# A change to a kernel

A Trainium2 kernel in raw Bass for eight cores. Each change is traced through the code before it is run; then its result is given, and at the end why.

## The inputs

From the reference program:

~~~python
kernel_name = 'mk_early_fusion_d1_tok_img4096_r4_9874d1'
~~~

The reference program's inputs, by name, type and shape, before any split over the cores:

~~~text
x: float32 [16, 128, 64, 2]
txt: float32 [16, 128, 1024]
L0_tok_log_dt: float32 [128]
L0_tok_B: float32 [128, 64, 2]
L0_tok_inv_A_real: float32 [128, 64]
L0_tok_A_imag: float32 [128, 64]
L0_attn_Win: float32 [128, 1024]
L0_attn_bin: float32 [128]
L0_attn_ln1_w: float32 [4, 128]
L0_attn_ln1_b: float32 [4, 128]
L0_attn_phz_re: float32 [4, 128]
L0_attn_phz_im: float32 [4, 128]
L0_attn_lc_re: float32 [4, 128]
L0_attn_lc_im: float32 [4, 128]
L0_attn_sc_lin: float32 [4, 128]
L0_attn_ln2_w: float32 [4, 128]
L0_attn_ln2_b: float32 [4, 128]
L0_attn_W1: float32 [4, 512, 128]
L0_attn_b1: float32 [4, 512]
L0_attn_W2: float32 [4, 128, 512]
L0_attn_b2: float32 [4, 128]
L0_attn_lnl_w: float32 [128]
L0_attn_lnl_b: float32 [128]
L0_attn_Wout: float32 [1024, 128]
L0_attn_bout: float32 [1024]
L0_ffn_gate_w: float32 [8, 1024]
L0_ffn_base_w: float32 [1024, 1024]
L0_ffn_base_b: float32 [1024]
L0_ffn_lora_A: float32 [8, 16, 1024]
L0_ffn_lora_B: float32 [8, 1024, 16]
~~~

## The kernel

This version passes the check below. Parts that the changes do not touch are left out, as marked.

~~~python
from contextlib import ExitStack
import numpy as np
import concourse.bass as bass
from concourse import mybir
F32 = mybir.dt.float32
F32R = mybir.dt.float32r
U32 = mybir.dt.uint32
ALU = mybir.AluOpType
ACT = mybir.ActivationFunctionType
AX = mybir.AxisListType
P = 128
CORES = 8
ALL_BATCH = 16
BATCH = ALL_BATCH // CORES
SEQ = 256
TOK = 128
VOC = 1024
KC = VOC // P
STATES = 64
DIM = 128
DFF = 512
FC = DFF // P
DEPTH = 4
EXPERTS = 8
RANK = 16
EPS = 1e-5
TILES = 2 * BATCH
# ... lines 28 to 38 left out
CA = BATCH * KC
POWERS = [P * a + NB * par for par in range(P // NB) for a in range(KC)]
# ... lines 41 to 48 left out
PI_IN = float(np.nextafter(np.float32(np.pi), np.float32(0)))
LN1_W, LN1_B, PHZ_RE, PHZ_IM, LC_RE, LC_IM, SC_LIN, LN2_W, LN2_B, B2, LNL_W, LNL_B = range(12)
N_VEC = 12
ER = EXPERTS * RANK
# ... lines 53 to 61 stand in the diff
WF_PIECE = N_WF // (LOADS * SPLITS)
assert WF_PIECE * LOADS * SPLITS == N_WF and WF_PIECE % 2 == 0
TILE_OF = [2 * b + 1 for b in range(BATCH)] + [2 * b for b in range(BATCH)]
assert BATCH == 2
# ... lines 66 to 71 left out
EARLY, EARLY_LAYERS = 8, 1
def double(eng, step, rot, products, layers, m, end):
    n_layers = layers.stop - layers.start
    while m < end:
        k = min(m, SEQ - 1 - m)
        here = lambda part: rot[:, part, layers, 1:1 + k]
        turn = lambda part: rot[:, part, layers, m:m + 1].to_broadcast([P, n_layers, k])
        part_of = lambda n: products[:, n, 0:n_layers * k].rearrange("p (l k) -> p l k", l=n_layers)
        step(*(eng.tensor_tensor(part_of(n), here(a), turn(b), ALU.mult)
               for n, (a, b) in enumerate(((0, 0), (1, 1), (0, 1), (1, 0)))))
        step(eng.tensor_tensor(rot[:, 0, layers, m + 1:m + 1 + k], part_of(0), part_of(1), ALU.subtract),
             eng.tensor_tensor(rot[:, 1, layers, m + 1:m + 1 + k], part_of(2), part_of(3), ALU.add))
        m *= 2
def double_one(eng, step, rot, products, l, m, end):
    while m < end:
        k = min(m, SEQ - 1 - m)
        here = lambda part: rot[:, part, l, 1:1 + k]
        turn = lambda part: rot[:, part, l, m:m + 1]
        step(*(eng.tensor_scalar(products[:, n, 0:k], here(1), turn(1 - n), None, ALU.mult) for n in range(2)))
        step(*(eng.scalar_tensor_tensor(rot[:, n, l, m + 1:m + 1 + k], here(0), turn(n), products[:, n, 0:k], ALU.mult, op)
               for n, op in enumerate((ALU.subtract, ALU.add))))
        m *= 2
def made(n, ring=RING):
    return n + (1 + ring)
def half(h):
    return slice(h * HALF, (h + 1) * HALF)
def half_made(n, h, ring=RING):
    return made(HALVES * n + h, HALVES * ring)
def free(n):
    return n + 1
def both_free(n):
    return HALVES * free(n)
def build(nc, log_dt, tok_a, tok_c, txt, win_n, bin_, vecs, b1, w1_t, w2_n, experts, row_bias, out):
    with ExitStack() as whole:
        def sb(ctx, name, shape, dt=F32):
            return ctx.enter_context(nc.sbuf_tensor(name, shape, dt))
        def psum(ctx, name, shape, dt=F32):
            return ctx.enter_context(nc.psum_tensor(name, shape, dt))
        def sem(ctx, name):
            return ctx.enter_context(nc.semaphore(name))
        hc = sb(whole, "hc", [P, BATCH, SEQ // P, DIM])
        row = sb(whole, "row", [P, TILES, VOC])
        ident = sb(whole, "ident", [P, P])
        center = sb(whole, "center", [P, P])
        center_sc = sb(whole, "center_sc", [P, DEPTH, P])
        minus_half = sb(whole, "minus_half", [P, 4])
        vec = sb(whole, "vec", [P, DEPTH, N_VEC])
        b1_sb = sb(whole, "b1_sb", [P, DEPTH, FC])
        w1 = sb(whole, "w1", [P, DEPTH, DFF])
        bin_row = sb(whole, "bin_row", [P, DIM])
        rot = sb(whole, "rot", [P, 2, DEPTH, SEQ])
        rotation_products = sb(whole, "rotation_products", [P, 4, P])
        rate = sb(whole, "rate", [P, DEPTH])
        kT = sb(whole, "kT", [P, CA, TOK])
        winc = sb(whole, "winc", [P, KC, DIM])
# ... lines 127 to 132 left out
        with ExitStack() as late:
            wf = sb(late, "wf", [P, 2, N_WF], F32R)
            layers_and_experts(nc, sb, psum, sem, experts, row_bias, row, hc, ident, center, center_sc, minus_half, vec, b1_sb,
                               w1, w2_raw, bin_row, rot, rotation_products, rate, state0, kT, winc, mv, wf, out)
def tokens_and_projection(nc, sb, psum, sem, log_dt, tok_a, tok_c, txt, win_n, bin_, vecs, b1, w1_t, w2_n,
                          hc, row, ident, center, center_sc, minus_half, vec, b1_sb, w1, w2_raw, bin_row, rot, rotation_products,
                          rate, state0, kT, winc, mv):
    with ExitStack() as ctx:
# ... lines 141 to 143 left out
        both = sb(ctx, "both", [P, 2, TOK, BATCH])
# ... lines 145 to 148 left out
        half = sb(ctx, "half", [P, DEPTH])
# ... lines 150 to 205 left out
        y2_made = sem(ctx, "y2_made")
# ... lines 207 to 242 left out
        def _(sp):
            sp.dma_start(ldt[:], log_dt.to_broadcast([P, TOK])).then_inc(par_in, 16)
            for part in (RE, IM):
                sp.dma_start(par[part], tok_a).then_inc(par_in, 16)
            sp.dma_start(vec[:], vecs).then_inc(vec_in, 16)
            for k in range(2):
                for part in (RE, IM):
                    sp.dma_start(c_in_sb[part, k], tok_c[k]).then_inc(c_in, 16)
            sp.dma_start(win[:], win_n).then_inc(win_in, 16)
            sp.dma_start(bin_sb[:], bin_).then_inc(win_in, 16)
            for b in range(BATCH):
                sp.dma_start(row[:, 2 * b + 1], txt[b]).then_inc(text_in[b], 16)
            sp.dma_start(b1_sb[:], b1).then_inc(ffn_in, 16)
            sp.dma_start(w1[:], w1_t).then_inc(ffn_in, 16)
            sp.dma_start(w2_raw[:], w2_n).then_inc(ffn_in, 16)
            sp.wait_ge(ffn_in, 48)
        @block.gpsimd
        def _(pool):
            count = [0]
            def step(*several):
                for ins in several:
                    count[0] += 1
                    ins.then_inc(pool_small, 1)
# ... lines 266 to 305 left out
            def expand_y(n):
# ... lines 307 to 310 left out
                pool.tensor_tensor(
                    y[:, n % RING_BLOCKS, 1], w_im[:, hs, NA:].unsqueeze(3).to_broadcast([P, H_BLOCK, NB1, NB0]),
                    n2[:, hs].unsqueeze(2).to_broadcast([P, H_BLOCK, NB1, NB0]), ALU.mult).then_inc(y2_made, 1)
# ... lines 314 to 326 left out
            pool.memset(half[:], 0.5).then_inc(consts, 1)
# ... lines 328 to 362 left out
        def _(dve):
            count = [0]
            def issue(ins):
                count[0] += 1
                ins.then_inc(dve_small, 1)
# ... lines 368 to 379 left out
            X, THETA, K, R, RHO, DT, EAR, T, OMT, EM1, E, S2, ER_, EI, PAR2, AR2, A2, Q, AR, TA = range(20)
# ... lines 381 to 411 left out
            dve.tensor_scalar(whole_turns, turns[:], ROUND, None, ALU.add).then_inc(rounded, 1)
# ... lines 413 to 417 left out
            dve.tensor_scalar(center[:], ident[:], -1.0 / DIM, None, ALU.add).then_inc(center_made, 1)
# ... lines 419 to 463 left out
            def expand(n):
# ... lines 465 to 480 left out
                dve.tensor_tensor(x[:, r], x_ps, x[:, r], ALU.add).then_inc(xs_made, 1)
# ... lines 482 to 492 left out
            def row_eps(at):
                dve.wait_ge(mv_made, at.stop)
                dve.tensor_scalar(var_eps[:, at], mv[:, at, 1], EPS, None, ALU.add).then_inc(ve_made, 1)
            def scale_items(i, of):
                dve.wait_ge(rstd_made, max(1, i - BATCH + 2))
                dve.scalar_tensor_tensor(place(hc, i), of, rstd[:, i:i + 1], bin_row[:], ALU.mult, ALU.add).then_inc(items_made, 1)
# ... lines 499 to 522 left out
        def _(act):
            X, THETA, K, R, RHO, DT, EAR, T, OMT, EM1, E, S2, ER_, EI = range(14)
# ... lines 525 to 530 left out
            act.activation(small[:, T], small[:, X], ACT.Tanh, scale=0.5).then_inc(act_small, 1)
# ... lines 532 to 534 left out
            def round_turns(q):
                act.wait_ge(turns_steps, q * TURN_STEPS + 1)
                act.wait_ge(dve_tables, TABLES * q)
                act.activation(whole_turns, turns[:], ACT.Copy, bias=ROUND).then_inc(rounded, 1)
            def sines(q):
# ... lines 540 to 544 left out
                def cosine(dst, part, at):
                    act.activation(dst, size_of_turn[part, :, at], ACT.Sin, scale=-TURN, bias=half_pi[part]).then_inc(trig_made, 1)
# ... lines 547 to 571 left out
            act.activation(winc[:].rearrange("p c d -> p (c d)"), win[:], ACT.Copy, scale=-1.0 / VOC, accum_out=win_mean[:]).then_inc(win_counted, 1)
            act.wait_ge(win_counted, 1)
            act.activation(win[:], win[:], ACT.Identity, bias=win_mean[:]).then_inc(win_centered, 1)
# ... lines 575 to 610 left out
        def _(pe):
            def expand(n):
# ... lines 613 to 616 left out
                pe.wait_ge(y2_made, n + 1)
# ... lines 618 to 632 left out
            def project(i):
# ... lines 634 to 639 left out
                for c in range(KC):
                    rows = xT[:, i, c] if i < BATCH else kT[:, (i - BATCH) * KC + c]
                    mm = pe.matmul(proj_bank[i], rows, winc[:, c], start=(c == 0), stop=(c == KC - 1))
                mm.then_inc(proj_done, 1)
            def center_weights():
                pe.wait_ge(center_made, 1)
                pe.wait_ge(win_centered, 1)
                for k, bank in enumerate(winc_bank):
                    for c in range(4):
                        at = slice((4 * k + c) * P, (4 * k + c + 1) * P)
                        mm = pe.matmul(bank[:, c], win[:, at], center[:], start=True, stop=True)
                    mm.then_inc(winc_done, 1)
# ... lines 652 to 654 left out
            def turn_text(k):
# ... lines 656 to 659 left out
                for c in range(4):
                    mm = pe.transpose(text_bank[k][:, c], row[:, 2 * b + 1, (4 * part + c) * P:(4 * part + c + 1) * P], ident[:])
# ... lines 662 to 665 left out
            center_weights()
# ... lines 667 to 675 left out
            for k in range(2):
                for c in range(4):
                    mm = pe.transpose(rows_bank[k][:, c], kT[:, 4 * k + c], ident[:])
                mm.then_inc(rows_turned, 1)
            project(BATCH)
def layers_and_experts(nc, sb, psum, sem, experts, row_bias, row, hc, ident, center, center_sc, minus_half, vec, b1_sb,
                       w1, w2_raw, bin_row, rot, rotation_products, rate, state0, kT, winc, mv, wf, out):
    with ExitStack() as ctx:
        def buf(name, shape, dt=F32):
# ... lines 685 to 693 stand in the diff
        xn = [buf(f"xn{n}", [P, CH, P]) for n in (1, 2)]
        w2c = buf("w2c", [P, DEPTH, FC, DIM])
# ... lines 696 to 701 stand in the diff
        y2 = buf("y2l", [P, SEQ])
        s = buf("s", [P, FC, SEQ])
        wf_raw = buf("wf_raw", [P, LOAD_RING - 1, SPLITS, WF_PIECE])
        bias = kT[:].rearrange("p a h -> p (a h)").rearrange("p (k v) -> p k v", k=2)
        late_stats = buf("late_stats", [P, HALVES, 6])
# ... lines 707 to 710 left out
        ag = buf("ag", [P, AG])
        z_hi = buf("z_hi", [P, RING, P], F32R)
        z_lo = buf("z_lo", [P, RING, P], F32R)
        r_stats = buf("r_stats", [P, HALVES, 6])
# ... lines 715 to 720 left out
        x_hi = buf("x_hi", [P, RING, VOC], F32R)
        x_lo = buf("x_lo", [P, RING, VOC], F32R)
# ... lines 723 to 734 left out
        banks = psum(ctx, "banks", [P, 8, 512])
        pair = lambda b: banks[:, b:b + 2].rearrange("p b v -> p (b v)")
        c_ps = [banks[:, b, 0:SEQ].rearrange("p (c d) -> p c d", c=CH) for b in (0, 3)]
        turned_y = banks[:, 1].rearrange("p (k l) -> p k l", k=2)
        gain = banks[:, 2].rearrange("p (k l) -> p k l", k=2)
        y = banks[:, 4, 0:SEQ]
        m_ps = [banks[:, 5 + j % 3, 0:SEQ] for j in range(FC)]
        low_ps = banks[:, 3, 0:P]
        level_ps = banks[:, 2, 0:1]
        ag_ps = banks[:, 0, 0:2 * AG].rearrange("p (k n) -> p k n", k=2)
        y_ps = pair(1)
        x_ps = pair(4)
# ... lines 747 to 756 stand in the diff
        late_rows_turned = sem(ctx, "late_rows_turned")
        late_rows_moved = sem(ctx, "late_rows_moved")
        late_counted = sem(ctx, "late_counted")
        late_aggregated = sem(ctx, "late_aggregated")
        late_ve_made = sem(ctx, "late_ve_made")
        late_rstd_made = sem(ctx, "late_rstd_made")
        late_projected = sem(ctx, "late_projected")
        late_items_made = sem(ctx, "late_items_made")
        weights_done = sem(ctx, "weights_done")
        weights_made = sem(ctx, "weights_made")
# ... lines 767 to 776 left out
        y2_made = sem(ctx, "y2l_made")
        m_done = sem(ctx, "m_done")
        s_made = sem(ctx, "s_made")
        load_in = [sem(ctx, f"load_in{r}") for r in range(LOAD_RING)]
        rot_steps = sem(ctx, "rot_steps")
        rot_dve_steps = sem(ctx, "rot_dve_steps")
        late_rotations = sem(ctx, "late_rotations")
        eps_made = sem(ctx, "eps_made")
        hi_made = sem(ctx, "hi_made")
        lo_made = sem(ctx, "lo_made")
        lo_dve_made = sem(ctx, "lo_dve_made")
        z_made = sem(ctx, "experts_z_made")
# ... lines 789 to 794 stand in the diff
        r_counted = sem(ctx, "experts_r_counted")
        r_aggregated = sem(ctx, "experts_r_aggregated")
        r_ve_made = sem(ctx, "experts_r_ve_made")
        r_rstd_made = sem(ctx, "experts_r_rstd_made")
        bias_counted = sem(ctx, "bias_counted")
        wout_counted = sem(ctx, "wout_counted")
# ... lines 801 to 819 left out
        result_made = sem(ctx, "experts_result_made")
        x_constants = sem(ctx, "experts_constants")
        x_waited = sem(ctx, "experts_waited")
# ... lines 823 to 829 stand in the diff
            return i % 2 == 0
        shared = w2_raw[:].rearrange("p l f -> p (l f)")[:, 0:SPLITS * WF_PIECE].rearrange("p (k w) -> p k w", k=SPLITS)
        def place_of(load):
            r = load % LOAD_RING
            return wf_raw[:, r] if r < LOAD_RING - 1 else shared
        def piece(n):
# ... lines 836 to 841 stand in the diff
        def carry(eng):
            eng.sem_inc(x_waited, 1)
        @block.sync
        def _(sp):
# ... lines 846 to 863 stand in the diff
            for t in range(TILES):
                for h in range(HALVES):
                    sp.wait_ge(result_made, half_made(t, h))
                    sp.dma_start(out[t // 2, (t % 2) * P:(t % 2 + 1) * P, half(h)], row[:, t, half(h)]).then_inc(stored, 16)
            sp.wait_ge(stored, 16 * TILES * HALVES)
        @block.gpsimd
        def _(pool):
# ... lines 871 to 877 left out
            def split_low(n):
                raw, at = piece(n)
                pool.wait_ge(hi_made, n + 1)
                pool.tensor_tensor(wf[:, 1, at], raw, wf[:, 0, at].bitcast(F32), ALU.subtract).then_inc(lo_made, 1)
# ... lines 882 to 887 stand in the diff
                pool.wait_ge(r_ve_made, t + 1)
                pool.tensor_tensor(r_rstd[:, t:t + 1], r_ve[:], minus_half[:, 0:1], ALU.pow).then_inc(r_rstd_made, 1)
            def row_bias(t):
                if t == 0:
                    pool.wait_ge(bias_in[1], 16)
                pool.wait_ge(row_level_made, t + 1)
                pool.tensor_tensor(row[:, t], row[:, t], bias[:, 1], ALU.add).then_inc(h2_b_made, 1)
            def slot(t, p, after):
                if t == 0:
                    biased_row(TILES - 1)
# ... lines 898 to 900 left out
            pool.memset(eps_part[:], (EPS / DIM) ** 0.5).then_inc(eps_made, 1)
            count = [0]
            def step(*several):
                for ins in several:
# ... lines 905 to 913 stand in the diff
                    row_rstd(0, one)
                if two is not None:
                    row_rstd(1, two)
                if not first_leads(i):
                    row_rstd(0, one)
                for n, (layers, have, want) in enumerate(late.get(i, [])):
                    double(pool, step, rot, rotation_products, layers, have, want)
# ... lines 921 to 937 stand in the diff
            biased_row(2)
            row_bias(0)
            slots(pool, slot)
        @block.vector
        def _(dve):
            count = [0]
            def step(*several):
                for ins in several:
                    count[0] += 1
                    ins.then_inc(rot_dve_steps, 1)
                dve.wait_ge(rot_dve_steps, count[0])
# ... lines 949 to 953 left out
            def split_low(n):
                raw, at = piece(n)
                dve.wait_ge(hi_made, n + 1)
                dve.tensor_tensor(wf[:, 1, at], raw, wf[:, 0, at].bitcast(F32), ALU.subtract).then_inc(lo_dve_made, 1)
# ... lines 958 to 961 left out
            def copy_second(u):
                dve.wait_ge(var_made[1], u + 1)
                dve.wait_ge(centered[1], u + 1)
                if u == 0:
                    dve.wait_ge(weights_made, 1)
                dve.tensor_tensor(hc[:, u % BATCH], c_ps[u % BATCH], b2_row[:, u // BATCH].unsqueeze(1).to_broadcast([P, CH, P]),
                                  ALU.add).then_inc(copied[1], 1)
            def late_row_stats():
                for h in range(HALVES):
                    dve.wait_ge(late_rows_turned, h + 1)
                    dve.bn_stats(late_stats[:, h], late_rows_ps[h]).then_inc(late_counted, 1)
            def late_row_moments():
                dve.wait_ge(late_counted, HALVES)
                dve.bn_aggr(late_mv, late_stats[:].rearrange("p a b -> p (a b)")).then_inc(late_aggregated, 1)
                dve.wait_ge(late_aggregated, 1)
                dve.tensor_scalar(late_ve[:], late_mv[:, 1:2], EPS, None, ALU.add).then_inc(late_ve_made, 1)
            def late_tokens():
                dve.wait_ge(late_projected, 1)
                dve.wait_ge(late_rstd_made, 1)
                dve.scalar_tensor_tensor(place(hc, LATE_TOKENS), late_proj_ps, late_rstd[:], bin_row[:], ALU.mult, ALU.add
                                         ).then_inc(late_items_made, 1)
            def gate_pick(t):
# ... lines 984 to 988 left out
                dve.tensor_tensor(ag[:], ag_ps[:, 0], ag[:], ALU.add).then_inc(ag_added, 1)
                dve.wait_ge(ag_added, made(t, 1))
                carry(dve)
                dve.max(top[:], ag[:, ER:AG]).then_inc(gate_steps, 1)
# ... lines 993 to 995 left out
                dve.max_index(top_at[:], top[:], ag[:, ER:AG]).then_inc(gate_steps, 1)
# ... lines 997 to 1001 left out
            def gate_weigh(t):
                g = t * GATE_STEPS
                dve.wait_ge(ratio_made, t + 1)
                dve.tensor_scalar(share[:, 0:1], ratio[:], -1.0, 1.0, ALU.mult, ALU.add).then_inc(gate_steps, 1)
                dve.tensor_scalar(share[:, 1:2], ratio[:], 1.0, None, ALU.add).then_inc(gate_steps, 1)
                dve.wait_ge(gate_steps, g + 7)
                dve.tensor_scalar(weight[:], picked[:, 0], share[:, 0:1], None, ALU.mult).then_inc(gate_steps, 1)
            def low_rank(t):
                g = t * GATE_STEPS
                dve.wait_ge(gate_steps, g + 9)
                dve.scalar_tensor_tensor(weight[:], picked[:, 1], share[:, 1:2], weight[:], ALU.mult, ALU.add).then_inc(weight_made, 1)
# ... lines 1013 to 1016 left out
            def finish(t, p):
                dve.wait_ge(h2_b_made, made(t))
                for h in range(HALVES):
                    dve.wait_ge(r_done, half_made(t, h, 1))
                    dve.scalar_tensor_tensor(row[:, t, half(h)], r_ps[:, half(h)], r_rstd[:, t:t + 1], row[:, t, half(h)],
                                             ALU.mult, ALU.add).then_inc(result_made, 1)
# ... lines 1023 to 1028 left out
            def wout_level():
                dve.wait_ge(wout_counted, 2)
                dve.tensor_tensor(wout_mean, sums[:, 1:2], sums[:, 2:3], ALU.add).then_inc(wout_mean_made, 1)
            def row_level(t):
                dve.wait_ge(level_done, t + 1)
                if t == 0:
                    dve.wait_ge(bias_counted, 1)
# ... lines 1036 to 1041 stand in the diff
                    dve.wait_ge(y_done, half_made(t, h, 1))
                    dve.scalar_tensor_tensor(row[:, t, half(h)], y_ps[:, half(h)], level[:, t:t + 1], row[:, t, half(h)],
                                             ALU.subtract, ALU.add).then_inc(h2_made, 1)
            def row_stats(t):
                for h in range(HALVES):
                    dve.wait_ge(h2_made, half_made(t, h, 1))
                    dve.bn_stats(r_stats[:, h], row[:, t, half(h)]).then_inc(r_counted, 1)
                dve.wait_ge(r_counted, HALVES * (t + 1))
# ... lines 1050 to 1053 left out
                dve.tensor_scalar(r_ve[:], r_mv[:, 1:2], EPS, None, ALU.add).then_inc(r_ve_made, 1)
            def row_low(t, p, hs=range(HALVES)):
                for h in hs:
                    dve.wait_ge(x_hi_made, half_made(t, h))
                    dve.tensor_tensor(x_lo[:, p, half(h)], x_ps[:, half(h)], x_hi[:, p, half(h)].bitcast(F32), ALU.subtract
# ... lines 1059 to 1062 left out
            def slot(t, p, after):
                gate_pick(t)
                gate_weigh(t)
                low_rank(t)
# ... lines 1067 to 1078 left out
            for l in range(EARLY_LAYERS):
                double_one(dve, step, rot, rotated, l, SEQ // 4, SEQ)
            for i in range(UNITS):
                one, two = halves(i)
                if first_leads(i):
                    if one >= BATCH:
                        copy_first(one)
                    normalize(0, one)
                if two is not None:
                    copy_second(two)
                    normalize(1, two)
                if not first_leads(i):
                    if one >= BATCH:
                        copy_first(one)
# ... lines 1093 to 1106 stand in the diff
                for part in range(2):
                    dve.wait_ge(turned_y_made, one + 1)
                    dve.tensor_tensor_scan(gain[:, part], rate[:, l:l + 1].to_broadcast([P, SEQ]), turned_y[:, part],
                                           state0[:, part, l:l + 1], ALU.mult, ALU.add).then_inc(gain_made, 1)
                if i == 0:
                    late_tokens()
                if one > 0:
                    dve.wait_ge(centered[1], one)
# ... lines 1115 to 1122 stand in the diff
            dve.sem_inc(x_lo_made, HALVES * RING)
            dve.sem_inc(result_made, HALVES * RING)
            dve.wait_ge(x_constants, 1)
            normalize(0, UNITS)
            copy_second(UNITS - 1)
            normalize(1, UNITS - 1)
# ... lines 1129 to 1138 left out
            normalize(0, UNITS + 1)
# ... lines 1140 to 1142 left out
        def _(act):
            def variance(k, u):
# ... lines 1145 to 1147 left out
                for c in range(CH):
                    ins = act.activation(squares[k][:, c], c_ps[u % BATCH][:, c], ACT.Square, scale=DIM ** -0.5,
                                         bias=eps_part[:], accum_out=var[k][:, c:c + 1])
                ins.then_inc(var_made[k], 1)
            def split_high(n):
                load, k = divmod(n, SPLITS)
                raw, at = piece(n)
                if k == 0:
                    act.wait_ge(load_in[load % LOAD_RING], 16 * (load // LOAD_RING + 1))
                act.activation(wf[:, 0, at], raw, ACT.Copy).then_inc(hi_made, 1)
            def move_weights(k):
                act.wait_ge(weights_done, k + 1)
                dst = b2_row[:] if k == 0 else w2c[:, k - 1]
                act.activation(dst, weights_ps[k], ACT.Copy).then_inc(weights_made, 1)
            def scaled_second(u):
                l = u // BATCH
                act.wait_ge(turned[1], u + 1)
                if u > 0:
                    act.wait_ge(m_done, FC * u)
                act.activation(y2[:], t_ps(1, u), ACT.Identity, bias=vec[:, l, LN2_B:LN2_B + 1],
                               scale=vec[:, l, LN2_W:LN2_W + 1]).then_inc(y2_made, 1)
            def hidden_silu(u):
                l = u // BATCH
                for j in range(FC):
                    act.wait_ge(m_done, FC * u + j + 1)
                    if u > 0:
                        act.wait_ge(centered[0], BATCH + u)
                    act.activation(s[:, j], m_ps[j], ACT.Silu, bias=b1_sb[:, l, j:j + 1]).then_inc(s_made, 1)
            def ahead_z(t):
                u = UNITS + t // 2
                act.wait_ge(turned[0], u + 1)
                act.wait_ge(centered[1], UNITS)
                if t >= RING:
                    act.wait_ge(z_lo_made, t - RING + 1)
                act.activation(z[:, t % RING], t_ps(0, u)[:, (t % 2) * P:(t % 2 + 1) * P], ACT.Identity, bias=vec[:, 0, LNL_B:LNL_B + 1],
# ... lines 1183 to 1188 left out
            def ahead_x(t, p):
                act.wait_ge(ag_base_done, free(t))
                for h in range(HALVES):
                    act.wait_ge(x_turned, half_made(t, h, 1))
# ... lines 1193 to 1207 stand in the diff
                act.wait_ge(x_turned, both_free(t + 1))
                act.wait_ge(r_counted, HALVES * (t + 1))
                act.activation(row[:, t], row[:, t], ACT.Identity, bias=level[:, t:t + 1]).then_inc(row_level_made, 1)
# ... lines 1211 to 1227 left out
            for i in range(UNITS):
                one, two = halves(i)
                if first_leads(i):
                    variance(0, one)
                if two is not None:
                    variance(1, two)
                if not first_leads(i):
                    variance(0, one)
                if i == 0:
                    for h in range(HALVES):
                        act.wait_ge(late_counted, h + 1)
# ... lines 1239 to 1248 stand in the diff
                act.wait_ge(turned[0], one + 1)
                if one > 0:
                    act.wait_ge(turned_y_made, one)
                act.activation(y, t_ps(0, one), ACT.Silu, bias=vec[:, l, LN1_B:LN1_B + 1],
                               scale=vec[:, l, LN1_W:LN1_W + 1]).then_inc(y_made, 1)
                if two is not None and first_leads(i):
                    scaled_second(two)
                if i == 0:
                    for k in range(3):
# ... lines 1258 to 1269 stand in the diff
            ahead_z(0)
            ahead_z_hi(0)
            scaled_second(UNITS - 1)
# ... lines 1273 to 1279 stand in the diff
            slots(act, slot)
        @block.tensor
        def _(pe):
            def keep_clock(n, bank):
                for _ in range(n):
                    pe.matmul(banks[:, bank, SEQ:SEQ + P], ident[:], ident[:], start=True, stop=True)
# ... lines 1286 to 1289 left out
            def state_before_mix(u):
                pe.wait_ge(xn_made[0], u + 1)
                if u >= BATCH:
                    pe.wait_ge(copied[0], u - BATCH + 1)
                add_state(u % BATCH, False)
            def center_mix(u):
                for part, conv in enumerate((conv_re, conv_im)):
                    pe.wait_ge(conv_made, 2 * u + part + 1)
                    for c in range(CH):
                        mm = pe.matmul(c_ps[u % BATCH][:, c], conv[:, c * P:(c + 1) * P], center_sc[:, u // BATCH], start=False,
                                       stop=(part == 1 and c == CH - 1))
# ... lines 1301 to 1306 stand in the diff
                mm.then_inc(turned[k], 1)
            def center_weights(k):
                if k < 2:
                    pe.wait_ge(late_rows_moved, k + 1)
                else:
                    pe.wait_ge(weights_made, k - 1)
                for c in range(FC):
# ... lines 1314 to 1325 stand in the diff
            def state_before_back(u):
                pe.wait_ge(xn_made[1], u + 1)
                pe.wait_ge(copied[1], u + 1)
                add_state(u % BATCH, False)
            def back(u, js=range(FC)):
                l = u // BATCH
                for j in js:
                    pe.wait_ge(s_made, FC * u + j + 1)
                    for c in range(CH):
                        mm = pe.matmul(c_ps[u % BATCH][:, c], s[:, j, c * P:(c + 1) * P], w2c[:, l, j], start=False,
                                       stop=(j == FC - 1 and c == CH - 1))
                if js[-1] == FC - 1:
                    mm.then_inc(centered[0], 1)
            late_kT = kT[:, KC:2 * KC]
            def late_turn():
                per = KC // HALVES
                for h in range(HALVES):
# ... lines 1343 to 1345 left out
            def late_project():
                for c in range(KC):
                    mm = pe.matmul(late_proj_ps, late_kT[:, c], winc[:, c], start=(c == 0), stop=(c == KC - 1))
                mm.then_inc(late_projected, 1)
            def wide(dst, x_hi_c, x_lo_c, at, start, stop, hs=range(HALVES), x_lo_at=None):
                for k, (x, lo) in enumerate(((x_hi_c, False), (x_hi_c, True), (x_lo_c, False))):
                    if k == 2 and x_lo_at is not None:
                        pe.wait_ge(x_lo_made, x_lo_at)
                    for h in hs:
                        w = wf[:, int(lo), at + h * HALF:at + (h + 1) * HALF]
                        mm = pe.matmul(dst[:, half(h)], x, w, start=(start and k == 0), stop=(stop and k == 2))
# ... lines 1357 to 1364 stand in the diff
                pe.matmul(level_ps, z[:, t % RING], wout_mean, start=True, stop=True).then_inc(level_done, 1)
                pe.wait_ge(z_lo_made, t + 1)
                for h in range(HALVES):
                    if h == HALVES - 1:
                        pe.wait_ge(level_made, t + 1)
                    wide(y_ps, z_hi[:, t % RING], z_lo[:, t % RING], WF_OUT, True, True, [h]).then_inc(y_done, 1)
            def turn_rows(t, hs=range(HALVES)):
                pe.wait_ge(x_lo_made, HALVES * (t + RING))
                for h in hs:
                    pe.wait_ge(h2_made, half_made(t, h, 1))
                    for c in range(h * KC // HALVES, (h + 1) * KC // HALVES):
                        mm = pe.transpose(x_ps[:, c * P:(c + 1) * P], row[:, t, c * P:(c + 1) * P], ident[:])
                    mm.then_inc(x_turned, 1)
            def low_and_gate(t, p):
                pe.wait_ge(ag_added, free(t))
                for c in range(KC):
                    if c % (KC // HALVES) == 0:
                        pe.wait_ge(x_lo_made, half_made(t, c // (KC // HALVES)))
                    cs = slice(c * P, (c + 1) * P)
                    w = wf[:, :, WF_AG + c * AG:WF_AG + (c + 1) * AG]
                    if c == 0:
                        pe.matmul(ag_ps, x_hi[:, p, cs], w, start=True, stop=False)
                    pe.matmul(ag_ps[:, 0], x_lo[:, p, cs], w[:, 0], start=False, stop=False)
                    if c > 0:
# ... lines 1389 to 1394 stand in the diff
                for c in chunks:
                    cs = slice(c * P, (c + 1) * P)
                    mm = wide(r_ps, x_hi[:, p, cs], x_lo[:, p, cs], WF_BASE + c * VOC, c == 0, False, hs,
                              half_made(t, 0) if c == 0 else None)
                    if c == KC - 1 and hs[-1] == HALVES - 1:
# ... lines 1400 to 1406 left out
            def low_output(t, h):
                pe.wait_ge(low_lo_made, made(t, 1))
                wide(r_ps, low_hi[:], low_lo[:], WF_B, False, True, [h]).then_inc(r_done, 1)
            def slot(t, p, after):
# ... lines 1411 to 1413 left out
                if t == 0:
                    low_and_gate(t, p)
                    turn_normal(0, UNITS + 1)
# ... lines 1417 to 1425 left out
                for h in range(HALVES):
                    base(t, p, [7], [h])
                    low_output(t, h)
            for i in range(UNITS):
                one, two = halves(i)
                if i == 0:
# ... lines 1432 to 1457 stand in the diff
                    pe.wait_ge(late_items_made, 1)
                    first_of(1)
                center_mix(one)
                if two is not None and first_leads(i):
                    back(two)
            for n in (ag_done, low_turned):
                pe.sem_inc(n, 1)
            for n in (y_done, x_turned, r_done):
                pe.sem_inc(n, HALVES)
            pe.sem_inc(ag_base_done, RING)
            keep_clock(6, 4)
            turn_normal(0, UNITS)
            turn_normal(1, UNITS - 1)
            state_before_back(UNITS - 1)
            output(0)
            hidden(UNITS - 1)
            turn_rows(0, [0])
            back(UNITS - 1)
# ... lines 1476 to 1478 left out
def kernel(x, txt, L0_tok_log_dt, L0_tok_B, L0_tok_inv_A_real, L0_tok_A_imag, L0_attn_Win, L0_attn_bin,
           L0_attn_ln1_w, L0_attn_ln1_b, L0_attn_phz_re, L0_attn_phz_im, L0_attn_lc_re, L0_attn_lc_im,
           L0_attn_sc_lin, L0_attn_ln2_w, L0_attn_ln2_b, L0_attn_W1, L0_attn_b1, L0_attn_W2, L0_attn_b2,
           L0_attn_lnl_w, L0_attn_lnl_b, L0_attn_Wout, L0_attn_bout, L0_ffn_gate_w, L0_ffn_base_w,
# ... lines 1483 to 1485 left out
    arr = np.asarray
    per_layer = [L0_attn_ln1_w, L0_attn_ln1_b, L0_attn_phz_re, L0_attn_phz_im, L0_attn_lc_re, L0_attn_lc_im,
                 L0_attn_sc_lin, L0_attn_ln2_w, L0_attn_ln2_b, L0_attn_b2]
    once = [np.broadcast_to(arr(v), (DEPTH, DIM)) for v in (L0_attn_lnl_w, L0_attn_lnl_b)]
    def chunked(w):
        w = arr(w)
        return w.reshape(-1, P, w.shape[-1]).transpose(1, 0, 2)
    low_rank = np.concatenate([arr(L0_ffn_lora_A).reshape(EXPERTS * RANK, VOC), arr(L0_ffn_gate_w)], axis=0)
    laid_out = {
        "log_dt": arr(L0_tok_log_dt).reshape(1, TOK),
        "tok_a": np.stack([arr(L0_tok_inv_A_real).T, arr(L0_tok_A_imag).T, arr(L0_tok_B)[..., 0].T,
                           arr(L0_tok_B)[..., 1].T], axis=1),
        "win_n": arr(L0_attn_Win),
        "bin_": arr(L0_attn_bin).reshape(DIM, 1),
        "vecs": np.stack([arr(v) for v in per_layer] + once).transpose(2, 1, 0),
        "b1": arr(L0_attn_b1).reshape(DEPTH, FC, P).transpose(2, 0, 1),
# ... lines 1502 to 1508 stand in the diff
    by_core = []
    for core in range(CORES):
        mine = slice(core * BATCH, (core + 1) * BATCH)
        by_core.append({**laid_out, "tok_c": arr(x)[mine].transpose(3, 2, 1, 0), "txt": arr(txt)[mine]})
# ... lines 1513 to 1516 left out
    args.append(nc.dram_tensor("out", (BATCH, SEQ, VOC), F32, kind="ExternalOutput").ap())
# ... lines 1518 to 1521 left out
~~~

## The check

Each version is built for the chip and then run in the instruction-level simulator with its race detector on. The run must end, and the outputs must be finite and agree with the reference within bounds. A version can fail by a data race, a semaphore race, a deadlock, NaN or inf, wrong values, a read of memory that it has not written, or a refusal by the build. The simulator fills memory that was never written with NaN and refuses most reads of bytes that still belong to an earlier tile.

## Change 1, to the kernel above

~~~diff
--- before.py
+++ after.py
@@ -53,9 +53,9 @@
 AG = ER + EXPERTS
 HALF = 512
 HALVES = VOC // HALF
-WF_BASE, WF_AG = 0, KC * VOC
-WF_OUT = WF_AG + KC * AG
-WF_B = WF_OUT + VOC
+WF_OUT, WF_BASE = 0, VOC
+WF_AG = WF_BASE + KC * VOC
+WF_B = WF_AG + KC * AG
 N_WF = WF_B + VOC
 LOADS, SPLITS = DEPTH * BATCH, 3
 LOAD_RING = 4
@@ -685,9 +685,7 @@
             return sb(ctx, name, shape, dt)
         CH = SEQ // P
         UNITS = DEPTH * BATCH
-        PIECES = LOADS * SPLITS
-        GROUP = 4
-        assert PIECES == GROUP * (UNITS - 2)
+        assert LOADS == UNITS
         squares = [buf(f"squares{n}", [P, CH, P]) for n in (1, 2)]
         var = [buf(f"var{n}", [P, CH]) for n in (1, 2)]
         rstd = [buf(f"l_rstd{n}", [P, CH]) for n in (1, 2)]
@@ -696,6 +694,7 @@
         b2_row = buf("b2_row", [P, DEPTH, DIM])
         conv_im = buf("conv_im", [P, SEQ])
         rotated = conv_im[:].rearrange("p (k m) -> p k m", k=2)
+        rotated_late = kT[:, KC:KC + 2]
         conv_re = buf("conv_re", [P, SEQ])
         warm = buf("layers_warm", [P, 1])
         eps_part = buf("eps_part", [P, 1])
@@ -747,10 +746,10 @@
         r_ps = pair(6)
         late_proj_ps = banks[:, 5, 0:P]
         late_rows_ps = [banks[:, b] for b in (6, 7)]
-        weights_ps = [banks[:, 6 + k % 2].rearrange("p (c d) -> p c d", d=DIM) for k in range(1 + DEPTH)]
+        weights_ps = [banks[:, b].rearrange("p (c d) -> p c d", d=DIM) for b in (6, 7, 6, 5, 6)]
         def t_ps(k, u):
             if u < UNITS - 1:
-                return banks[:, 1 if k else 2, 0:SEQ]
+                return banks[:, 7, SEQ:2 * SEQ] if k else banks[:, 2, 0:SEQ]
             if k:
                 return banks[:, 4, SEQ:2 * SEQ] if u == UNITS - 1 else None
             return banks[:, 2, 0:SEQ] if u == UNITS - 1 else banks[:, 0 if u == UNITS else 3, SEQ:2 * SEQ]
@@ -789,6 +788,7 @@
         z_hi_made = sem(ctx, "experts_z_hi_made")
         z_lo_made = sem(ctx, "experts_z_lo_made")
         row_b_made = sem(ctx, "experts_row_b_made")
+        row_half_made = sem(ctx, "experts_row_half_made")
         y_done = sem(ctx, "experts_y_done")
         h2_made = sem(ctx, "experts_h2_made")
         h2_b_made = sem(ctx, "experts_h2_b_made")
@@ -823,7 +823,7 @@
         bias_in = [sem(ctx, f"experts_bias_in{k}") for k in range(2)]
         stored = sem(ctx, "stored")
         block = ctx.enter_context(nc.Block())
-        LATE_NEEDED = [0, 2, 4, 5]
+        LATE_NEEDED = [0, 1, 3, 4]
         def halves(i):
             return (i if i < UNITS else None), (i - 1 if i > 0 else None)
         def first_leads(i):
@@ -836,6 +836,8 @@
             load, k = divmod(n, SPLITS)
             return place_of(load)[:, k], slice(n * WF_PIECE, (n + 1) * WF_PIECE)
         GATE_STEPS = 9
+        POOL_LOWS, PIECES = SPLITS - 1, LOADS * SPLITS
+        ROT_DVE_STEPS = 4 * 2 * (EARLY_LAYERS + 1)
         def slots(eng, slot):
             for t in range(TILES):
                 slot(t, t % RING, min(2, TILES - 1 - t))
@@ -846,18 +848,16 @@
             def load_bias(k):
                 sp.dma_start(bias[:, k], row_bias[k:k + 1].to_broadcast([P, VOC])).then_inc(bias_in[k], 16)
             for n in range(LOADS):
-                if n == 1:
+                if n == LOAD_RING - 1:
                     load_bias(0)
-                if n == LOAD_RING - 1:
                     sp.wait_ge(weights_done, 1 + DEPTH)
                 if n == LOAD_RING + 1:
                     sp.wait_ge(late_projected, 1)
+                    sp.wait_ge(rot_dve_steps, ROT_DVE_STEPS)
                     load_bias(1)
                 if n >= LOAD_RING:
-                    done = SPLITS * (n - LOAD_RING + 1)
-                    sp.wait_ge(lo_made, done - done // GROUP)
-                    if done >= GROUP:
-                        sp.wait_ge(lo_dve_made, done // GROUP)
+                    sp.wait_ge(lo_made, POOL_LOWS * (n - LOAD_RING + 1))
+                    sp.wait_ge(lo_dve_made, n - LOAD_RING + 1)
                 at = SPLITS * WF_PIECE
                 sp.dma_start(place_of(n), experts[:, n * at:(n + 1) * at].rearrange("p (k w) -> p k w", k=SPLITS)
                              ).then_inc(load_in[n % LOAD_RING], 16)
@@ -882,6 +882,13 @@
             def late_row_rstd():
                 pool.wait_ge(late_ve_made, 1)
                 pool.tensor_tensor(late_rstd[:], late_ve[:], minus_half[:, 0:1], ALU.pow).then_inc(late_rstd_made, 1)
+            def biased_half(t, h):
+                pool.wait_ge(bias_in[0], 16)
+                ins = pool.tensor_tensor(row[:, t, half(h)], row[:, t, half(h)], bias[:, 0, half(h)], ALU.add)
+                if h == HALVES - 1:
+                    ins.then_inc(row_b_made, 1)
+                else:
+                    ins.then_inc(row_half_made, 1)
             def biased_row(t):
                 pool.tensor_tensor(row[:, t], row[:, t], bias[:, 0], ALU.add).then_inc(row_b_made, 1)
             def row_scale(t):
@@ -905,9 +912,8 @@
                     count[0] += 1
                     ins.then_inc(rot_steps, 1)
                 pool.wait_ge(rot_steps, count[0])
-            late = {0: [(slice(EARLY_LAYERS, DEPTH), SEQ // 8, SEQ // 4), (slice(1, 2), SEQ // 4, SEQ)],
-                    1: [(slice(2, DEPTH), SEQ // 4, SEQ // 2), (slice(2, 3), SEQ // 2, SEQ)],
-                    2: [(slice(3, 4), SEQ // 2, SEQ)]}
+            late = {0: [(slice(EARLY_LAYERS, DEPTH), SEQ // 8, SEQ // 4), (slice(2, DEPTH), SEQ // 4, SEQ // 2)],
+                    1: [(slice(2, 3), SEQ // 2, SEQ), (slice(3, 4), SEQ // 2, SEQ)]}
             for i in range(UNITS):
                 one, two = halves(i)
                 if first_leads(i):
@@ -921,17 +927,19 @@
                     pool.sem_inc(late_rotations, 1)
                     if i == 0 and n == 0:
                         late_row_rstd()
-                if i >= 2:
-                    for k in range(GROUP - 1):
-                        split_low((i - 2) * GROUP + k)
-                if i == UNITS - 1:
-                    pool.wait_ge(bias_in[0], 16)
-                    biased_row(0)
+                if i > 0:
+                    for k in range(POOL_LOWS):
+                        split_low((i - 1) * SPLITS + k)
+                if i >= UNITS - HALVES:
+                    biased_half(0, i - (UNITS - HALVES))
+            split_low(PIECES - SPLITS)
             pool.sem_inc(row_b_made, RING)
             pool.sem_inc(h2_b_made, RING)
             row_rstd(0, UNITS)
             row_rstd(1, UNITS - 1)
             pool.wait_ge(z_lo_made, 2)
+            for k in range(1, SPLITS):
+                split_low(PIECES - SPLITS + k)
             biased_row(1)
             row_scale(0)
             row_rstd(0, UNITS + 1)
@@ -1036,6 +1044,7 @@
                 at = TILE_OF.index(t)
                 dve.scalar_tensor_tensor(level[:, t:t + 1], level_ps, bias_mean, mv[:, at, 0:1], ALU.add, ALU.add).then_inc(level_made, 1)
             def residual(t):
+                dve.wait_ge(row_half_made, 1)
                 dve.wait_ge(row_b_made, made(t))
                 dve.wait_ge(level_made, t + 1)
                 for h in range(HALVES):
@@ -1093,14 +1102,10 @@
                     normalize(0, one)
                 if i == 0:
                     late_row_stats()
-                if i >= 2 and not first_leads(i):
-                    split_low((i - 1) * GROUP - 1)
                 l = one // BATCH
                 if one % BATCH == 0 and l >= EARLY_LAYERS:
                     dve.wait_ge(late_rotations, LATE_NEEDED[l])
                 dve.wait_ge(y_made, one + 1)
-                if two is not None:
-                    dve.wait_ge(y2_made, two + 1)
                 dve.tensor_tensor(turned_y, y.unsqueeze(1).to_broadcast([P, 2, SEQ]), rot[:, :, l], ALU.mult).then_inc(turned_y_made, 1)
                 if i == 0:
                     late_row_moments()
@@ -1115,8 +1120,12 @@
                 for part, conv in enumerate((conv_re[:], conv_im[:])):
                     dve.wait_ge(gain_made, 2 * one + part + 1)
                     dve.tensor_tensor(conv, gain[:, part], rot[:, part, l], ALU.mult).then_inc(conv_made, 1)
-                if i >= 2 and first_leads(i):
-                    split_low((i - 1) * GROUP - 1)
+                if i > 0:
+                    split_low(i * SPLITS - 1)
+                if i == 1:
+                    dve.wait_ge(late_projected, 1)
+                    dve.wait_ge(late_rotations, 1)
+                    double_one(dve, step, rot, rotated_late, 1, SEQ // 4, SEQ)
             for n in (ag_added, low_made, low_lo_made):
                 dve.sem_inc(n, 1)
             dve.sem_inc(h2_made, HALVES)
@@ -1193,15 +1202,15 @@
                     act.activation(x_hi[:, p, half(h)], x_ps[:, half(h)], ACT.Copy).then_inc(x_hi_made, 1)
             def bias_sum():
                 act.wait_ge(bias_in[0], 16)
+                act.wait_ge(wout_counted, 2)
                 act.activation(x_hi[:, 0], bias[:, 0], ACT.Copy, scale=1.0 / VOC, accum_out=bias_mean).then_inc(bias_counted, 1)
             def wout_sum(k):
                 if k == 0:
-                    act.wait_ge(bias_counted, 1)
-                    act.wait_ge(hi_made, PIECES)
+                    act.wait_ge(hi_made, SPLITS)
                 else:
                     act.wait_ge(wout_counted, 1)
-                    act.wait_ge(lo_made, PIECES - PIECES // GROUP)
-                    act.wait_ge(lo_dve_made, PIECES // GROUP)
+                    act.wait_ge(lo_made, POOL_LOWS)
+                    act.wait_ge(lo_dve_made, 1)
                 act.activation(x_hi[:, 0], wf[:, k, WF_OUT:WF_OUT + VOC].bitcast(F32), ACT.Copy, scale=1.0 / VOC,
                                accum_out=sums[:, 1 + k:2 + k]).then_inc(wout_counted, 1)
             def level_back(t):
@@ -1239,10 +1248,8 @@
                         act.activation(row[:, TILE_OF[LATE_TOKENS], half(h)], late_rows_ps[h], ACT.Copy).then_inc(late_rows_moved, 1)
                 if 1 <= i <= 2:
                     move_weights(2 + i)
-                if 0 < i < UNITS - 1:
-                    split_high((i - 1) * GROUP)
-                if i == UNITS - 1:
-                    wout_sum(0)
+                if i > 0:
+                    split_high(i * SPLITS)
                 if two is not None and not first_leads(i):
                     scaled_second(two)
                 l = one // BATCH
@@ -1258,12 +1265,14 @@
                         move_weights(k)
                 if two is not None:
                     hidden_silu(two)
-                if 0 < i < UNITS - 1:
-                    for k in range(1, GROUP):
-                        split_high((i - 1) * GROUP + k)
+                for k in range(1 if i > 0 else 0, SPLITS):
+                    split_high(i * SPLITS + k)
                 if i == 2:
+                    wout_sum(0)
+                if i == 3:
+                    wout_sum(1)
+                if i == UNITS - 1:
                     bias_sum()
-            wout_sum(1)
             act.sem_inc(x_hi_made, HALVES * RING)
             variance(0, UNITS)
             variance(1, UNITS - 1)
@@ -1273,7 +1282,7 @@
             ahead_z(1)
             ahead_z_hi(1)
             hidden_silu(UNITS - 1)
-            act.wait_ge(wout_counted, 2)
+            act.wait_ge(bias_counted, 1)
             ahead_x(0, 0)
             variance(0, UNITS + 1)
             level_back(0)
@@ -1301,6 +1310,8 @@
                 mm.then_inc(centered[1], 1)
             def turn_normal(k, u):
                 pe.wait_ge(xn_made[k], u + 1)
+                if k and u > 0:
+                    pe.wait_ge(s_made, FC * u)
                 dst = t_ps(k, u)
                 for c in range(CH):
                     mm = pe.transpose(dst[:, c * P:(c + 1) * P], xn[k][:, c], ident[:])
@@ -1314,12 +1325,12 @@
                     w = vec[:, c, B2:B2 + 1].to_broadcast([P, P]) if k == 0 else w2_raw[:, k - 1, c * P:(c + 1) * P]
                     mm = pe.matmul(weights_ps[k][:, c], w, center[:], start=True, stop=True)
                 mm.then_inc(weights_done, 1)
-            def hidden(u):
+            def hidden(u, js=range(FC)):
                 l = u // BATCH
                 pe.wait_ge(y2_made, u + 1)
                 if u > 0:
                     pe.wait_ge(s_made, FC * u)
-                for j in range(FC):
+                for j in js:
                     if j >= 3:
                         pe.wait_ge(s_made, FC * u + j - 2)
                     pe.matmul(m_ps[j], w1[:, l, j * P:(j + 1) * P], y2[:], start=True, stop=True).then_inc(m_done, 1)
@@ -1357,8 +1368,8 @@
                 return mm
             def output(t):
                 if t == 0:
-                    pe.wait_ge(lo_made, PIECES - PIECES // GROUP)
-                    pe.wait_ge(lo_dve_made, PIECES // GROUP)
+                    pe.wait_ge(lo_made, POOL_LOWS)
+                    pe.wait_ge(lo_dve_made, 1)
                     pe.wait_ge(wout_mean_made, 1)
                 pe.wait_ge(z_made, t + 1)
                 pe.wait_ge(h2_made, both_free(t))
@@ -1389,6 +1400,9 @@
                         mm = pe.matmul(ag_ps, x_hi[:, p, cs], w, start=False, stop=c == KC - 1)
                 mm.then_inc(ag_done, 1)
             def base(t, p, chunks, hs=range(HALVES)):
+                if t == 0 and chunks[0] == 0:
+                    pe.wait_ge(lo_made, PIECES - LOADS + 1)
+                    pe.wait_ge(lo_dve_made, LOADS - 1)
                 if chunks[0] == 0:
                     pe.wait_ge(result_made, HALVES * (t + RING))
                     pe.wait_ge(x_hi_made, half_made(t, 0))
@@ -1432,26 +1446,29 @@
                     first_of(0)
                     late_turn()
                     late_project()
-                if i == 1:
-                    center_weights(3)
-                if i == 2:
-                    center_weights(4)
-                if i >= 2:
-                    keep_clock(4 if i == 2 else 6, 7)
+                if 1 <= i <= 2:
+                    center_weights(2 + i)
                 if first_leads(i):
+                    if i > 2:
+                        keep_clock(4, 6)
                     turn_normal(0, one)
-                if two is not None:
+                    state_before_mix(one)
+                    if two is not None:
+                        turn_normal(1, two)
+                        state_before_back(two)
+                        if i == 2:
+                            pe.wait_ge(weights_made, 3 + i)
+                        hidden(two)
+                else:
                     turn_normal(1, two)
                     state_before_back(two)
-                if not first_leads(i):
+                    if i == 1:
+                        pe.wait_ge(weights_made, 3 + i)
+                    hidden(two, [0])
                     turn_normal(0, one)
-                if two is not None:
-                    if i <= 2:
-                        pe.wait_ge(weights_made, 3 + i)
-                    hidden(two)
-                if two is not None and not first_leads(i):
+                    hidden(two, range(1, FC))
                     back(two)
-                state_before_mix(one)
+                    state_before_mix(one)
                 if i == 0:
                     for k in range(3):
                         center_weights(k)
@@ -1502,7 +1519,7 @@
         "w1_t": arr(L0_attn_W1).transpose(2, 0, 1),
         "w2_n": arr(L0_attn_W2).transpose(1, 0, 2),
         "experts": np.concatenate([chunked(w).reshape(P, -1) for w in (
-            arr(L0_ffn_base_w).T, low_rank.T, arr(L0_attn_Wout).T,
+            arr(L0_attn_Wout).T, arr(L0_ffn_base_w).T, low_rank.T,
             arr(L0_ffn_lora_B).transpose(0, 2, 1).reshape(EXPERTS * RANK, VOC))], axis=1),
         "row_bias": np.stack([arr(L0_attn_bout), arr(L0_ffn_base_b)]),
     }
~~~

### Trace

1. Hunks in order.
- Column order of `wf`: OUT first, then BASE, AG, B; `experts` concatenation reordered at the end.
- `GROUP` and its assert go; `PIECES` moves below `GATE_STEPS`, with `POOL_LOWS = 2` and `ROT_DVE_STEPS`.
- `rotated_late = kT[:, KC:KC + 2]`.
- `weights_ps` on banks 6, 7, 6, 5, 6; `t_ps(1, u)` moves from bank 1 to the upper half of bank 7.
- New semaphore `row_half_made`; `LATE_NEEDED = [0, 1, 3, 4]`.
- Sync: bias 0 loads at n = 3, bias 1 waits for `rot_dve_steps`; ring waits become 2 and 1 per load.
- Pool: `biased_half`, a shorter `late`, two lows per unit, three trailing lows.
- DVE: `row_half_made` wait, removed `y2_made` wait, one low per unit, `double_one` for layer 1 at i == 1.
- ACT: `bias_sum`, `wout_sum` and `split_high` moved.
- PE: `turn_normal` wait, `hidden(u, js)`, `output` and `base` waits, new unit order.

2. Sizes. AG = 128 + 8 = 136. Offsets: OUT 0..1024, BASE 1024..9216, AG 9216..10304, B 10304..11328; N_WF = 11328. LOADS*SPLITS = 24, and WF_PIECE = 472. The host order Wout, base, low_rank, B gives 1024 + 8192 + 1088 + 1024, the same layout. Wout occupies pieces 0, 1 and 2 (columns 0 to 1416), so load 0 covers it.

3. Split counts. ACT at i = 0 runs `range(0, 3)`, pieces 0..2; at i > 0, piece 3i then 3i+1 and 3i+2. Total 24, in order, so `hi_made` = n + 1 means piece n. Pool at i = 1 does pieces 0, 1; at i = 7 pieces 18, 19; then `split_low(21)`, later 22 and 23. DVE at i does 3i-1: 2, 5, ..., 20. Pool total 14 + 1 + 2 = 17, DVE 7, sum 24. Each piece once.

4. Load ring. Load 4 waits `lo_made >= 2`, `lo_dve_made >= 1`: pieces 0, 1, 2. Load 7 waits 8 and 4: pieces 0..11, covering load 3 in `shared`. The low follows the high through `hi_made`, so both readers are finished. Load 3 goes into `shared`, which is `w2_raw`, after `weights_done >= 5`; all five `center_weights` have then finished. PE issues the fifth at i = 2. ACT needs load 3 at i = 3, so does that block i = 2? At i = 2 ACT needs pieces 6..8, load 2. No cycle.

5. Bias 0 lands in `kT[:, 0:8]` (k = 0 is half of kT's 16 x 128). It was loaded at n == 1 and is now at n == 3, before the `weights_done` wait. `late_kT` is chunks 8..15, the other half. Earlier readers of kT[:, 0:8] belong to the first phase, and the move is later than before. Bias 1 fills kT[:, 8:16] after `late_projected` and `rot_dve_steps >= 16`.

6. ROT_DVE_STEPS: `double_one` from m = 64 to 256 runs m = 64 (k = 64) and 128 (k = 127), two trips with four instructions each: 8 per layer. The early layer gives 8, layer 1 another 8: 16 = 4*2*2. All DVE increments pass through `step`, so 16 means complete. `rotated_late` is [P, 2, 128], and k = 127 fits. It is written over kT chunks 8 and 9, read by `late_turn` and `late_project`; DVE waits `late_projected`, incremented on the last projection matmul. TensorE matmuls finish in program order; `late_turn` precedes it in the code. Closed.

7. Layer 1 rotation. Pool at i = 0 doubles layers 1..3 from 32 to 64, then layers 2..3 from 64 to 128; `products[:, n, 0:n_layers*k]` holds 3*32 = 96 or 2*64 = 128 within 128. At i = 1: layers 2, then 3, from 128, k = 127. `late_rotations` increments: 2 at i = 0, 2 at i = 1. DVE waits `late_rotations >= 1` before layer 1; reads entries 1..64 and writes 65..255. Layer 2 needs 3, layer 3 needs 4: match `LATE_NEEDED`. The first half of `late_rotations` is a sem_inc after `step` waited. DVE uses layer 1 at i = 2, after its own waited `step`. Is Pool touching layer 1 then? Only the first double, complete at 1. Closed.

8. PSUM bank 7 upper half, columns 256..511, for `t_ps(1, u)`. `m_ps` uses banks 5, 6, 7 columns 0..255: j = 0 and 3 in bank 5, 1 in bank 6, 2 in bank 7. PE transposes normal two into bank 7 after `xn_made[1]` and `s_made >= 4u`, so ACT has read the previous unit's m. For u = 0 the wait is skipped: bank 7 users then are `late_rows_ps[1]` and `weights_ps[1]`. PE `center_weights(1)` followed by ACT `move_weights(1)`: at i = 1 PE calls `center_weights(3)`, which waits `weights_made >= 2`, covering the copy out of bank 7. DVE `bn_stats` of bank 7 precedes through `late_rows_moved`/`late_counted`. Closed.

9. ACT reads bank 7 in `scaled_second(u)` after `turned[1]`. Meanwhile PE writes: in the else branch `hidden(two, [0])` goes to bank 5 after `y2_made >= u+1`; bank 7 at j = 2 is after that too. In the leading branch `hidden(two)` has the same wait. Between, `turn_normal(0, one)` uses bank 2. `keep_clock(4, 6)` writes bank 6 columns 256..383 at even i > 2, in front of `turn_normal(0, one)`. Could ACT still be reading `m_ps[1]`, bank 6, of unit i-2? At i-1 (odd) PE ran `back(two)` waiting on every `s_made` of that unit, i-2. So bank 6 is idle. Closed.

10. `weights_ps[3]` in bank 5, `center_weights(3)` at i = 1. Bank 5 also held `late_proj_ps`, read by DVE `late_tokens`; PE at i = 0 waits `late_items_made` before `first_of(1)`. Closed. ACT `move_weights(3)` at i = 1; `hidden(0, [0])` at i = 1 waits `weights_made >= 4`, so bank 5 is free. `center_weights(4)` writes bank 6 at i = 2 after `weights_made >= 3`; bank 6 also held `m_ps[1]` of unit 0, whose `s_made` was waited by `back(0)` at i = 1. At i = 2 `hidden(1)` waits `weights_made >= 5`. Closed. `center_weights(2)` in bank 6 waits `weights_made >= 1`. Closed.

11. Possible deadlock at even i. PE: `turn_normal(0)`, `state_before_mix`, `turn_normal(1, two)`, `state_before_back`, `hidden(two)`, `center_mix(one)`, `back(two)`. `state_before_back` waits `copied[1]`, from DVE `copy_second`, before DVE's y wait. ACT at even i: variance(0), variance(1), `split_high`, y silu, `scaled_second`, `hidden_silu`. PE `hidden` j = 3 waits `s_made >= 4u+1`. ACT `hidden_silu` for u > 0 waits `centered[0] >= BATCH + u`. PE's `hidden` j = 3 happens before `back(two)` of this unit; `centered[0]` gets `BATCH` initially, plus one per back, so it needs backs of units 0..u-1: done. `normalize(1)` on DVE needs `centered[1]`, of two's mix, from the previous trip. No cycle.

12. The removed DVE wait `y2_made` guarded bank 1: DVE writes `turned_y` (bank 1) while ACT read `t_ps(1)` there. That operand has moved to bank 7, so the wait has no duty. `t_ps(1, UNITS-1)` is bank 4 as before; the new `s_made >= 28` wait in `turn_normal(1, 7)` is met by unit 6's silu.

13. Odd i order: PE `hidden(two, [0])` waits `y2_made`, ACT `scaled_second` precedes y silu, and PE `turn_normal(0, one)` comes after. ACT's next is y silu on `turned[0]`. `normalize(0, one)` on DVE follows `copy_second`; `state_before_mix` last waits `copied[0]`. ACT `variance(0, one)` comes after `variance(1)`. No cycle. `hidden` re-called repeats met waits, apart from the `s_made >= 4u+1` of j = 3, which ACT's `hidden_silu` of j = 0 meets.

14. ACT `wout_sum` at i = 2: `hi_made >= 3`; at i = 3 `lo_made >= 2`, `lo_dve_made >= 1`: pieces 0..2 low by Pool and DVE at i = 1. Pool pieces 0 and 1 in order cover `lo_made = 2`. `bias_sum` at i = 7 needs `bias_in[0]`, and writes x_hi[:, 0] after `wout_counted` 2. DVE `wout_level` needs `wout_counted` 2. Bias 0 is read by Pool `biased_half` and `biased_row` too, reads against reads. `ahead_x` then waits `bias_counted`. Closed.

15. `row_b_made`: `biased_half(0, 0)` at i = 6 on `row_half_made`, half 1 at i = 7 on `row_b_made`; then `sem_inc(row_b_made, RING)`. The sem_inc could overtake the final half. `made(t)` = t + 1 + RING for t = 0, so RING + 1 is needed and the engine increment is required. `row_half_made` covers half 0. Row tile 0 at i = 6: TILE_OF = [1, 3, 0, 2], so tile 0 is item 2 and `late_rows` moves tile TILE_OF[LATE_TOKENS] at i = 0; `late_row` writes are waited by PE `late_rows_moved`, though Pool reaches i = 6 only after `hi_made >= 16`, which ACT increments after those copies in its FIFO. Tile 0 was equally handled at i = 7 before.

16. `base` waits `lo_made >= 24 - 8 + 1 = 17`, `lo_dve_made >= 7`: all lows. The Pool's trailing lows 22 and 23 come after `z_lo_made >= 2`. Does z_lo depend on base? `ahead_z(1)` and `ahead_z_hi(1)` precede `ahead_x(0, 0)` on ACT; z needs only `turned[0]` of unit 8 and `centered[1]`. PE `turn_normal(0, UNITS)` precedes `output`. The gate matmuls (`low_and_gate(0)`, columns 9216..10304 are pieces 19..21) are issued in `slot`, and lines 1411 to 1413 just before are left out. Pieces 19, 20 and 21 are low-split by Pool at i = 7, DVE at i = 7 and Pool after the loop. If `low_and_gate` ran before `base`, piece 21's low could be unordered; but `x_lo_made` gates it, and the printed `base(t, p, [7], [h])` shows that chunks 0..6 stand in omitted lines. Pool `split_low(21)` precedes `row_rstd(0, UNITS)` and so z, y, h2 and the row transposes: z depends on that rstd. Pool completion order across instructions: eight cores are unsynchronised, but a waited rstd semaphore implies each core ended its earlier share. So the gate is ordered in time, though without `base`'s waits ahead of it a semaphore observer that tracks `lo_made` only would need the chain. DVE's piece 20 likewise precedes `level`/`h2` on its queue.

17. `output(0)` reads OUT at pieces 0..2 under `lo_made >= 2` and `lo_dve_made >= 1`. `low_output` reads B (pieces 21..23) after `base` waited 17. ACT and DVE x_hi use before: `wout_sum` writes x_hi[:, 0] early, and nothing else reads it then.

18. Forecast. The riskiest new access is DVE's scratch `rotated_late` in kT against PE's late projection and the bias 1 load; `dve.wait_ge(late_projected, 1)` and `sp.wait_ge(rot_dve_steps, ROT_DVE_STEPS)` close it. The residual doubt is the gate's read of piece 21. No certain fault stands, so a pass is expected.

Verdict before the run: it passes the check (chance of passing: 73 in 100).

### Result

The version passed the check.

## Why change 1 passed

A near version failed with a data race:

~~~text
PsumBankConflict: PSUM bank conflict (core 0): PE WRITE(banks) and the earlier Activation READ(banks) both use PSUM bank 7, partitions 0-31, and nothing orders them: the earlier instruction is Activation instruction #134 and engine PE is only synchronized with Activation instructions through #131.
Prior Instruction I-1667 : ACT Activation wait:S[weights_done]>=4 out=[dt.float32@w2c_set+1024:[[2048, 128], [1, 512]]] in=[dt.float32@banks_set+3584:[[4096, 128], [1, 512]], 0, 1, 0] func=ActivationFunctionType.Copy  update:S[weights_made]++1
[cut]
~~~

From that version to this one:

~~~diff
--- before.py
+++ after.py
@@ -747,5 +747,5 @@
         late_proj_ps = banks[:, 5, 0:P]
         late_rows_ps = [banks[:, b] for b in (6, 7)]
-        weights_ps = [banks[:, 6 + k % 2].rearrange("p (c d) -> p c d", d=DIM) for k in range(1 + DEPTH)]
+        weights_ps = [banks[:, b].rearrange("p (c d) -> p c d", d=DIM) for b in (6, 7, 6, 5, 6)]
         def t_ps(k, u):
             if u < UNITS - 1:
@@ -1450,5 +1450,5 @@
                     center_weights(2 + i)
                 if first_leads(i):
-                    if i >= 2:
+                    if i > 2:
                         keep_clock(4, 6)
                     turn_normal(0, one)
~~~

The easiest place to break is PSUM bank 7 at `i == 1`. The change moves `t_ps(1, u)` to `banks[:, 7, SEQ:2 * SEQ]`, and `turn_normal(1, 0)` gets no protection from its new `s_made` wait, which needs `u > 0`. PE issues it soon after `center_weights(3)`, and the printed wait that covers `move_weights(3)`, `pe.wait_ge(weights_made, 3 + i)`, comes only before `hidden(two, [0])`.

In the near version `6 + k % 2` puts `weights_ps[3]` in bank 7. The message's Activation read waits `weights_done` >= 4 and starts at element 3584 = 7 × 512, so it is `move_weights(3)`. The message does not name the PE write, but between `center_weights(3)` and the `weights_made >= 4` wait the only write to bank 7 in the printed PE code is `turn_normal(1, 0)`. That read spans all 512 columns of the bank, so it overlaps the transposes' columns 256 to 511. Different columns would not have helped either: the Trainium skill's PSUM page says two engines on one bank and quadrant collide whatever the address.

Here `(6, 7, 6, 5, 6)` puts that operand in bank 5, where the next PE write is `hidden(0, [0])`, behind `weights_made >= 4`. The last earlier bank 7 copy, `move_weights(1)`, is covered because `center_weights(3)` waits `weights_made >= 2`.

`if i > 2` keeps `keep_clock(4, 6)` off bank 6 at `i == 2`, where `move_weights(4)` may still be reading. That second conflict was not run on its own.

On a chip. No chip run of this version is shown, and a pass in the simulator leaves that open.

The trace in hindsight. The forecast was right. Steps 8 and 10 decided it: bank 7 is covered by `weights_made >= 2`, and the bank 5 operand by `weights_made >= 4`. Step 18 named another access as riskiest.

Step 7 is false: "reads entries 1..64". The second trip of `double_one` (m = 128, k = 127) reads 1..127 and the turn at 128; the entries above 64 come from DVE's own first trip, after its `step` wait, so the closure stands.

Step 15's `hi_made >= 16` is miscounted. Pool enters `i == 6` once piece 13 has needed 14, and `biased_half(0, 0)` follows the low of piece 16, which waits for 17. The order that the step claims still holds.

Step 11's "gets `BATCH` initially", step 15's use of `LATE_TOKENS` and step 16's place of the gate rest on left-out lines. The pass settles step 16's doubt about piece 21 for the simulator only.

To carry over. When a PSUM operand moves to another bank, list every user of that bank in any column, including the early one-time copies, and find the wait before the first write, above all for a first unit that skips the steady-state wait.
